# A change to a kernel

A Trainium2 kernel in raw Bass. Each change is traced through the code before it is run; then its result is given, and at the end why.

## The kernel

This version passes the check below. Parts that the changes do not touch are left out, as marked.

~~~python
import concourse.bass as bass
from concourse import mybir
from contextlib import ExitStack
def graph_layer(nc: bass.Bass, x, adj, ln1_g, ln1_b, ln2_g, ln2_b, Wq, bq, Wk, bk, Wv, bv, Wo, bo, W1, b1, W2, b2,
                out):
    fp32 = mybir.dt.float32
    f32r = mybir.dt.float32r
    u8 = mybir.dt.uint8
    ALU = mybir.AluOpType
    ACT = mybir.ActivationFunctionType
    AX = mybir.AxisListType
    GRAPHS, NODES, DIM = x.shape
    FF = W1.shape[1]
    HEADS, DH = 8, DIM // 8
    P = 128
# ... lines 16 to 18 left out
    QSCALE = float(DH) ** -0.5
    KC = DIM // P
    HP = HEADS // 2
    FC = FF // P
    GS = P // NODES
    SL = 4
    TOK = SL * P
    GT = TOK // NODES
    TILES = GRAPHS * NODES // TOK
    UNITS = 3 * KC
    Q0, K0, V0 = 0, KC, 2 * KC
# ... lines 30 to 40 left out
    with ctx:
        def keep(name, shape, dt=fp32):
            return ctx.enter_context(nc.sbuf_tensor(name, shape, dt))
        def sem(name):
            return ctx.enter_context(nc.semaphore(name))
        ident = keep("ident", [P, P])
        ones = keep("ones", [P, P])
        g1_col = keep("g1_col", [P, KC])
        b1n_col = keep("b1n_col", [P, KC])
        g2_col = keep("g2_col", [P, KC])
        b2n_col = keep("b2n_col", [P, KC])
        bq_col = keep("bq_col", [P, KC])
        bk_col = keep("bk_col", [P, KC])
        bv_col = keep("bv_col", [P, KC])
        bh_col = keep("bh_col", [P, FC])
        bo_row = keep("bo_row", [P, DIM])
# ... lines 57 to 70 left out
        def at(name, slot, shape, dt=fp32):
            return nc.alloc_sbuf_tensor_at(name, shape, dt, offset=base + int(slot * CH))
        wq_hi = at("wq_hi", 0, [P, KC, DIM], f32r)
        wq_lo = at("wq_lo", 4, [P, KC, DIM], f32r)
        wk_hi = at("wk_hi", 8, [P, KC, DIM], f32r)
        wk_lo = at("wk_lo", 12, [P, KC, DIM], f32r)
        wv_hi = at("wv_hi", 16, [P, KC, DIM], f32r)
        wv_lo = at("wv_lo", 20, [P, KC, DIM], f32r)
        zT_hi = [at(f"zT_hi{j}", 32 - 8 * j, [P, KC, TOK], f32r) for j in range(2)]
        zT_lo = [at(f"zT_lo{j}", 36 - 8 * j, [P, KC, TOK], f32r) for j in range(2)]
        wo_hi = at("wo_hi", 40, [P, KC, DIM], f32r)
        wo_lo = at("wo_lo", 44, [P, KC, DIM], f32r)
        qT = [at(f"qT{j}", 68 - 12 * j, [P, HP, TOK]) for j in range(2)]
        kT = [at(f"kT{j}", 72 - 12 * j, [P, HP, TOK]) for j in range(2)]
        v = [at(f"v{j}", 76 - 12 * j, [P, SL, DIM]) for j in range(2)]
        xs = at("xs", 80, [P, SL, DIM])
        z = at("z", 84, [P, 2, DIM])
# ... lines 88 to 102 stand in the diff
                at("raw1_3", 36, [P, FF])]
        off1 = at("off1", 97, [P, DIM])
        w2_hi = at("w2_hi", 32, [P, FC, DIM], f32r)
        w2_lo = at("w2_lo", 48, [P, FC, DIM], f32r)
        yT_hi = [at(f"yT_hi{j}", 68 + 8 * j, [P, KC, TOK], f32r) for j in range(2)]
        yT_lo = [at(f"yT_lo{j}", 72 - 8 * j, [P, KC, TOK], f32r) for j in range(2)]
        ys = [at("ys0", 80, [P, SL, DIM]), at("ys1", 86, [P, SL, DIM])]
# ... lines 110 to 112 left out
        raw2 = at("raw2", 96, [P, 2, DIM])
        def bank(name, shape):
            return ctx.enter_context(nc.psum_tensor(name, shape, fp32))
        ps_unit = [bank(f"ps_unit{j}", [P, DIM]) for j in range(2)]
        ps_zT = bank("ps_zT", [P, KC, P])
# ... lines 118 to 123 stand in the diff
        ident_set = sem("ident_set")
        cols_loaded = sem("cols_loaded")
        rows_loaded = sem("rows_loaded")
        raw_loaded = [sem(f"raw_loaded{m}") for m in range(4)]
        w_hi_ready = sem("w_hi_ready")
        w_ready = sem("w_ready")
        bias_mm = sem("bias_mm")
        bias_ready = sem("bias_ready")
# ... lines 132 to 134 left out
        bq_added = sem("bq_added")
# ... lines 136 to 138 left out
        mask_ready = sem("mask_ready")
# ... lines 140 to 147 left out
        unit_done = sem("unit_done")
        unit_out = sem("unit_out")
        s_done = sem("s_done")
# ... lines 151 to 160 left out
        oT_hi_ready = sem("oT_hi_ready")
        oT_ready = sem("oT_ready")
        o_done = sem("o_done")
        xr_ready = sem("xr_ready")
        x1_ready = sem("x1_ready")
        x1_stored = [sem(f"x1_stored{t}") for t in range(SL)]
# ... lines 167 to 172 stand in the diff
        w1_bias_ready = sem("w1_bias_ready")
        raw2_loaded = [sem(f"raw2_loaded{j}") for j in range(2)]
        w2_hi_ready = sem("w2_hi_ready")
        w2_ready = sem("w2_ready")
        y_loaded = [[sem(f"y_loaded{j}_{t}") for t in range(SL)] for j in range(2)]
# ... lines 178 to 189 left out
        LN2 = TILES * SL
        @block.sync
        def _(sp):
            def load_x(i, t):
                if not (isinstance(i, int) and i < 1):
                    sp.wait_ge(z_ready, 4 * (i - 1) + t + 1)
                sp.dma_start(xs[:, t, :], x_v[i, t, :, :]).then_inc(x_loaded[t], 16)
            def load_xr(i, t):
                if not first(i):
                    sp.wait_ge(x1_stored[t], 16 * i)
                sp.dma_start(xr[:, t, :], x_v[i, t, :, :]).then_inc(xr_loaded[t], 16)
# ... lines 201 to 204 left out
            def store_x1(i, t):
                sp.wait_ge(x1_ready, 4 * i + t + 1)
                sp.dma_start(x1_v[i, t, :, :], xr[:, t, :]).then_inc(x1_stored[t], 16)
            for t in range(SL):
                load_x(0, t)
            for c, dst in ((ln1_g, g1_col), (ln1_b, b1n_col), (bq, bq_col), (bk, bk_col), (bv, bv_col)):
                sp.dma_start(dst[:, :], c).then_inc(cols_loaded, 16)
            for m, w in enumerate((Wq, Wk, Wv, Wo)):
                sp.dma_start(raw[m][:, :, :], chunked(w)).then_inc(raw_loaded[m], 16)
            for c, dst in ((ln2_g, g2_col), (ln2_b, b2n_col), (b1, bh_col)):
                sp.dma_start(dst[:, :], c).then_inc(rows_loaded, 16)
            for c, dst in ((bo, bo_row), (b2, by_row)):
                sp.dma_start(dst[:, :], row(c)).then_inc(rows_loaded, 16)
# ... lines 218 to 225 left out
            def attention_tile(i, j, more=True, next_x=True):
                sp.wait_ge(mask_ready, i + 1)
                for t in range(SL):
                    if next_x:
                        load_x(i + 3, t)
                    store_x1(i, t)
                    if more and t:
                        load_xr(i + 1, t - 1)
                if more:
                    load_xr(i + 1, SL - 1)
                if next_x or (isinstance(i, int) and i + 2 < TILES):
                    load_adj(i + 2, j)
            w1_v = W1.rearrange("(c p) n -> c p n", p=P)
            def load_raw1(c):
                sp.dma_start(raw1[c][:, :], w1_v[c, :, :]).then_inc(raw1_loaded[c], 16)
            def load_y(i, j, t):
                if isinstance(i, int) and i < 2:
                    sp.wait_ge(x1_stored[t], 16 * (i + 1))
                    if i == 0:
                        sp.wait_ge(z_ready, LN2)
                else:
                    sp.wait_ge(out_stored[t], 16 * (i - 1))
                sp.dma_start(ys[j][:, t, :], x1_v[i, t, :, :]).then_inc(y_loaded[j][t], 16)
# ... lines 249 to 253 left out
            sp.wait_ge(w_ready, 4 * KC)
            sp.wait_ge(off_ready, 4)
# ... lines 256 to 258 left out
            sp.wait_ge(unit_done, UNITS * (TILES - 1))
# ... lines 260 to 263 left out
            attention_tile(TILES - 2, 0, next_x=False)
            for t in range(SL):
                store_x1(TILES - 1, t)
            for t in range(SL):
                sp.wait_ge(x1_stored[t], 16 * TILES)
            w2_v = W2.rearrange("(c p) n -> c p n", p=P)
            def load_raw2(c):
# ... lines 271 to 277 stand in the diff
            for t in range(SL):
                load_y(1, 1, t)
            for c in range(2, FC):
                load_raw2(c)
            def store_out(i, j, t):
                sp.wait_ge(out_ready, 4 * i + t + 1)
                sp.dma_start(out_v[i, t, :, :], ys[j][:, t, :]).then_inc(out_stored[t], 16)
# ... lines 285 to 296 left out
            for t in range(SL):
                sp.wait_ge(out_stored[t], 16 * TILES)
        @block.gpsimd
        def _(pool):
# ... lines 301 to 303 left out
            pool.memset(ones[:, :], 1.0).then_inc(ident_set, 1)
# ... lines 305 to 307 left out
            def add_chunks(m):
                pool.wait_ge(prod_ready, KC * (m + 1))
                pool.tensor_tensor(prod[:, 0:2, :], prod[:, 0:2, :], prod[:, 2:4, :], ALU.add).then_inc(prod_halved, 1)
                pool.wait_ge(prod_halved, m + 1)
                pool.tensor_tensor(off[:, m, :], prod[:, 0, :], prod[:, 1, :], ALU.add).then_inc(off_ready, 1)
            def norm_power(m, slot):
                pool.wait_ge(moments_ready, m + 1)
                pool.tensor_tensor(var_eps[:, slot, :], moments[:, slot, 1:2], eps[:, :], ALU.add)\
                    .then_inc(vareps_ready, 1)
                pool.wait_ge(vareps_ready, m + 1)
                pool.tensor_tensor(rstd[:, slot, :], var_eps[:, slot, :], neg_half[:, :], ALU.pow)\
                    .then_inc(rstd_ready, 1)
            def add_bias(i, t):
                pool.wait_ge(xr_loaded[t], 16 * (i + 1))
# ... lines 322 to 331 stand in the diff
                    if t < norms:
                        norm_power(4 * (i + 2) + t + 1, (t + 1) % 2)
                    add_bias(i, t)
            with pool.Fori(0, (TILES - 4) // 2) as pair:
                i = 2 * pair
                attention_tile(i)
                attention_tile(i + 1)
            attention_tile(TILES - 4)
            attention_tile(TILES - 3, norms=SL - 1)
            attention_tile(TILES - 2, norms=0)
            def norm_rows(m, i, j, t):
                norm_power(LN2 + m, t % 2)
# ... lines 344 to 352 stand in the diff
                i = 2 * pair
                for j in range(2):
                    for t in range(SL):
                        norm_rows(4 * (i + j) + t, i + j, j, t)
        @block.scalar
        def _(act):
            def cut_hi(w_hi, m, c, g):
                act.activation(w_hi[:, c, :], raw[m][:, c, :], ACT.Copy, scale=g).then_inc(w_hi_ready, 1)
            def out_zT(m, src, hi, t):
                act.wait_ge(zT_done, m + 1)
                act.activation(hi[:, :, t * P:(t + 1) * P], src[:, :, :], ACT.Copy).then_inc(zT_hi_ready, 1)
            def out_unit(i, j, u):
                act.wait_ge(unit_done, UNITS * i + u + 1)
                ps = ps_unit[u % 2]
                if u < K0:
                    ins = act.activation(qT[j][:, u, :], ps[:, :], ACT.Identity, bias=bq_col[:, u:u + 1],
                                         scale=QSCALE)
                elif u < V0:
                    c = u - K0
                    ins = act.activation(kT[j][:, c, :], ps[:, :], ACT.Identity, bias=bk_col[:, c:c + 1])
                else:
                    ins = act.activation(v[j][:, u - V0, :], ps[:, :], ACT.Copy)
                ins.then_inc(unit_out, 1)
            def out_pT(n):
                act.wait_ge(pT_done, n + 1)
                act.activation(probsT[:, :, :], ps_pT[:, :, :], ACT.Copy).then_inc(pT_ready, 1)
            def out_o(n):
                act.wait_ge(pv_done, n + 1)
                for g in range(GS):
                    act.activation(oT_hi[:, :, g * NODES:(g + 1) * NODES],
                                   ps_o[g][:, 0:HP * NODES].rearrange("p (h q) -> p h q", q=NODES), ACT.Copy)\
                       .then_inc(oT_hi_ready, 1)
# ... lines 385 to 393 stand in the diff
                    act.wait_ge(raw_loaded[m], 16)
                cut_hi((wq_hi, wk_hi, wv_hi, wo_hi)[m], m, c, g1_col[:, c:c + 1] if m < 3 else 1.0)
            def weigh(m):
                if m:
                    act.wait_ge(off_ready, m)
# ... lines 399 to 426 stand in the diff
                    if project:
                        out_unit(i + 1, 1 - j, 3 * t)
                    out_o(n)
                    if project or t < SL - 1:
                        exps(n + 1)
                    if project:
                        out_unit(i + 1, 1 - j, 3 * t + 1)
                    if norm:
# ... lines 435 to 440 stand in the diff
                   .then_inc(w1_hi_ready, 1)
            with act.Fori(0, (TILES - 2) // 2) as pair:
# ... lines 443 to 459 stand in the diff
            def gelu(n, c, s):
                act.wait_ge(h_done, n + 1)
                if not (isinstance(n, int) and n < 2):
                    act.wait_ge(h_parts_ready, n - 1)
                act.activation(h[:, s, :], ps_unit[s][:, :], ACT.Gelu, bias=bh_col[:, c:c + 1]).then_inc(h_ready, 1)
            act.wait_ge(o_done, SL * TILES)
            act.wait_ge(w1_ready, KC)
            cut_w2(0)
            act.wait_ge(w1_bias_ready, 1)
# ... lines 469 to 486 left out
        def _(dve):
            def cut_lo(w_hi, w_lo, m, c, g, n):
                dve.wait_ge(w_hi_ready, n + 1)
                dve.scalar_tensor_tensor(out=w_lo[:, c, :], in0=raw[m][:, c, :], scalar=g,
                                         in1=w_hi[:, c, :].bitcast(fp32), op0=ALU.mult, op1=ALU.subtract)\
                   .then_inc(w_ready, 1)
            def row_stats(m, s, rows, behind=None):
                dve.bn_stats(stats[:, s, :], rows).then_inc(stats_ready, 1)
                dve.wait_ge(stats_ready, m + 1)
                if behind is not None:
                    behind()
                dve.bn_aggr(moments[:, s, :], stats[:, s, :]).then_inc(moments_ready, 1)
            def stats_x(i, t, behind=None):
                dve.wait_ge(x_loaded[t], 16 * (i + 1))
                row_stats(4 * i + t, t % 2, xs[:, t, :], behind)
            def normalise(m, s, rows, alternate=False):
                dve.wait_ge(rstd_ready, m + 1)
                if not (isinstance(m, int) and m < 2):
                    dve.wait_ge(zT_done, m - 1 if alternate else m)
                dve.tensor_scalar(z[:, s if alternate else 0, :], rows, moments[:, s, 0:1], rstd[:, s, 0:1], ALU.subtract, ALU.mult)\
                   .then_inc(z_ready, 1)
            def turn(m):
                dve.wait_ge(z_ready, m + 1)
                rows = z[:, 0, :].rearrange("p (c f) -> p c f", f=P)
                for a in range(0, P, 32):
                    for b in range(0, P, 32):
                        ins = dve.transpose(zT[b:b + 32, :, a:a + 32], rows[a:a + 32, :, b:b + 32])
                ins.then_inc(zT_done, 1)
            def lo_zT(m, src, hi, lo, t):
                dve.wait_ge(zT_hi_ready, m + 1)
                cols = slice(t * P, (t + 1) * P)
                dve.tensor_tensor(lo[:, :, cols], src[:, :, :], hi[:, :, cols].bitcast(fp32), ALU.subtract)\
                   .then_inc(zT_ready, 1)
            def make_mask(i, j):
                if isinstance(i, int):
                    dve.wait_ge(adj_loaded[j], 32 * (i // 2 + 1))
                else:
                    dve.wait_ge(adj_loaded[j], 16 * (i - j) + 32)
                dve.tensor_scalar(mask[:, j, :, :], adj_b[:, j, :, :], KEEP, NEG, ALU.mult, ALU.add)\
                   .then_inc(mask_ready, 1)
            def softmax_front(n, i, j, t):
                dve.wait_ge(s_done, n + 1)
                dve.wait_ge(mask_ready, i + 1)
                m = mask[:, j, GS * t:GS * (t + 1), :].rearrange("p (a g) k -> p a g k", a=1)\
                    .to_broadcast([P, HP, GS, NODES])
                dve.tensor_tensor(probs[:, :, :, :], ps_s[:, :, :, :], m, ALU.min).then_inc(masked, 1)
                dve.wait_ge(masked, n + 1)
                p3 = probs[:, :, :, :].rearrange("p h g k -> p (h g) k")
                dve.tensor_reduce(rowmax[:, :], p3, AX.X, ALU.max).then_inc(rowmax_ready, 1)
                dve.wait_ge(rowmax_ready, n + 1)
                dve.tensor_tensor(p3, p3, spread(rowmax), ALU.subtract).then_inc(shifted, 1)
            def spread(rows):
                return rows[:, :].rearrange("p (h a) -> p h a", a=1).to_broadcast([P, GS * HP, NODES])
            def softmax_back(n):
                dve.wait_ge(exp_ready, n + 1)
                p3 = probs[:, :, :, :].rearrange("p h g k -> p (h g) k")
                dve.tensor_reduce(rowsum[:, :], p3, AX.X, ALU.add).then_inc(rowsum_ready, 1)
                dve.wait_ge(rowsum_ready, n + 1)
                dve.reciprocal(rowrec[:, :], rowsum[:, :]).then_inc(rowrec_ready, 1)
                dve.wait_ge(rowrec_ready, n + 1)
                dve.tensor_tensor(p3, p3, spread(rowrec), ALU.mult).then_inc(probs_ready, 1)
            def lo_o(n):
                for g in range(GS):
                    dve.wait_ge(oT_hi_ready, 2 * n + g + 1)
                    cols = slice(g * NODES, (g + 1) * NODES)
                    ins = dve.tensor_tensor(oT_lo[:, :, cols],
                                            ps_o[g][:, 0:HP * NODES].rearrange("p (h q) -> p h q", q=NODES),
                                            oT_hi[:, :, cols].bitcast(fp32), ALU.subtract)
                ins.then_inc(oT_ready, 1)
            def residual(n, t):
# ... lines 557 to 562 stand in the diff
                normalise(t, t % 2, xs[:, t, :], alternate=True)
                if t + 2 < SL:
# ... lines 565 to 606 stand in the diff
                dve.tensor_scalar(off1[:, :], raw1[0][:, quarter], b2n_col[:, 0:1], None, ALU.mult)\
                   .then_inc(off1_step, 1)
                for c in range(1, KC):
                    dve.wait_ge(off1_step, (KC - 1) * t + c)
                    dve.scalar_tensor_tensor(out=off1[:, :], in0=raw1[c][:, quarter], scalar=b2n_col[:, c:c + 1],
                                             in1=off1[:, :], op0=ALU.mult, op1=ALU.add)\
                       .then_inc(off1_ready if c == KC - 1 else off1_step, 1)
            def attention_tile(i, j, project=True, norm=True, more_rows=True, w1_bias=False):
                for t in range(SL):
                    n = 4 * i + t
                    if norm:
                        def rows_now():
                            normalise(n + 2 * SL, t % 2, xs[:, t, :])
                        if t < SL - 1:
                            stats_x(i + 2, t + 1, rows_now)
                        elif more_rows:
                            stats_x(i + 3, 0, rows_now)
# ... lines 624 to 629 stand in the diff
                        else:
                            make_mask(i + 1, 1 - j)
                            softmax_front(n + 1, i + 1, 1 - j, 0)
# ... lines 633 to 642 stand in the diff
                attention_tile(i, 0)
                attention_tile(i + 1, 1)
# ... lines 645 to 659 stand in the diff
                                         in1=w1_hi[:, c, :].bitcast(fp32), op0=ALU.mult, op1=ALU.subtract)\
# ... lines 661 to 679 stand in the diff
                   .then_inc(w2_ready, 1)
            def cut_h(i, c, s):
                n = FC * i + c
                dve.wait_ge(h_ready, n + 1)
                if c == 1 and not first(i):
                    dve.wait_ge(acc_done, SL * i)
                elif c >= 2 or not first(i):
                    dve.wait_ge(mlp_done, (FC - 1) * i + max(c - 1, 0))
# ... lines 688 to 691 left out
            def finish(i, j, t):
                dve.wait_ge(acc_done, 4 * i + t + 1)
                dve.wait_ge(yb_ready, 4 * i + t + 1)
                dve.tensor_tensor(ys[j][:, t, :], ps_acc[t], ys[j][:, t, :], ALU.add).then_inc(out_ready, 1)
# ... lines 696 to 732 left out
        def _(pe):
# ... lines 734 to 737 left out
            def transpose_rows(m, s):
                pe.wait_ge(z_ready, m + 1)
                if not (isinstance(m, int) and m < 1):
                    pe.wait_ge(zT_ready, m)
                for c in range(KC):
                    ins = pe.transpose(ps_zT[:, c, :], z[:, s, c * P:(c + 1) * P], ident[:, :])
                ins.then_inc(zT_done, 1)
            def unit(i, j, u, behind=None):
                if u == 0:
                    pe.wait_ge(zT_ready, 4 * (i + 1))
                if not (isinstance(i, int) and UNITS * i + u < 2):
                    pe.wait_ge(unit_out, UNITS * i + u - 1)
                ps = ps_unit[u % 2][:, :]
                for c in range(KC):
                    if c == KC - 1 and behind is not None:
                        behind()
                    if u < V0:
                        hi, lo = (wq_hi, wq_lo) if u < K0 else (wk_hi, wk_lo)
                        cols = slice(u % KC * P, (u % KC + 1) * P)
                        ins = three(ps, hi[:, c, cols], lo[:, c, cols], zT_hi[j][:, c, :], zT_lo[j][:, c, :],
                                    c == 0, c == KC - 1)
                    else:
                        rows = slice((u - V0) * P, (u - V0 + 1) * P)
                        ins = three(ps, zT_hi[j][:, c, rows], zT_lo[j][:, c, rows], wv_hi[:, c, :], wv_lo[:, c, :],
                                    c == 0, c == KC - 1)
                ins.then_inc(unit_done, 1)
            def await_scores(n, i, t):
                if t == 0:
                    pe.wait_ge(unit_out, UNITS * i + V0)
                if not (isinstance(n, int) and n < 1):
                    pe.wait_ge(masked, n)
            def scores(n, j, t):
                for g in range(GS):
                    tokens = slice((GS * t + g) * NODES, (GS * t + g + 1) * NODES)
                    for hp in range(HP):
                        for e in range(2):
                            rows = slice(e * DH, (e + 1) * DH)
                            ins = pe.matmul(ps_s[rows, hp, g, :], qT[j][rows, hp, tokens], kT[j][rows, hp, tokens],
                                            start=True, stop=True)
                ins.then_inc(s_done, 1)
            def transpose_probs(n):
                pe.wait_ge(probs_ready, n + 1)
                for hp in range(HP):
                    ins = pe.transpose(ps_pT[:, hp, :], probs[:, hp, :, :].rearrange("p g k -> p (g k)"), ident[:, :])
                ins.then_inc(pT_done, 1)
            def await_attend(n, i, t):
                if t == 0:
                    pe.wait_ge(unit_out, UNITS * (i + 1))
                pe.wait_ge(pT_ready, n + 1)
            def attend(n, j, t):
                for g in range(GS):
                    rows = slice(g * NODES, (g + 1) * NODES)
                    for e in range(2):
                        for hp in range(HP):
                            head = 2 * hp + e
                            ins = pe.matmul(ps_o[g][e * DH:(e + 1) * DH, hp * NODES:(hp + 1) * NODES],
                                            v[j][rows, t, head * DH:(head + 1) * DH],
                                            probsT[rows, hp, e * NODES:(e + 1) * NODES], start=True, stop=True)
                ins.then_inc(pv_done, 1)
            def project_out(n):
                pe.wait_ge(oT_ready, n + 1)
                if not (isinstance(n, int) and n < 1):
                    pe.wait_ge(x1_ready, n)
                for c in range(KC):
                    ins = three(ps_x1[:, :], oT_hi[:, c, :], oT_lo[:, c, :], wo_hi[:, c, :], wo_lo[:, c, :],
                                c == 0, c == KC - 1)
                ins.then_inc(o_done, 1)
            def bias_column(m, dst):
                pe.wait_ge(off_ready, m + 1)
                for o in range(KC):
                    ins = pe.matmul(dst[:, o:o + 1], off[:, m, o * P:(o + 1) * P], ones[:, 0:1], start=True,
                                    stop=True)
                ins.then_inc(bias_mm, 1)
            pe.wait_ge(ident_set, 5)
            for t in range(SL):
                transpose_rows(t, t % 2)
            for u in range(UNITS):
# ... lines 815 to 826 stand in the diff
                    scores(0, 0, 0)
                if u == UNITS - 1:
                    pe.wait_ge(off_ready, 4)
                    pe.matmul(ps_x1[:, :], ones[:, :], off[:, 3, :], start=True, stop=True).then_inc(bias_mm, 1)
            pe.wait_ge(bias_ready, 4)
            pe.wait_ge(w_ready, 4 * KC)
            def attention_tile(i, j, project=True, w1_bias=False, y_rows=False):
                for t in range(SL):
                    n = 4 * i + t
                    def awaits():
                        if t < SL - 1:
                            await_scores(n + 1, i, t + 1)
                        elif project:
                            await_scores(n + 1, i + 1, 0)
                        await_attend(n, i, t)
                    transpose_probs(n)
                    if project:
                        unit(i + 1, 1 - j, 3 * t, awaits)
                    elif t < SL - 1:
                        await_scores(n + 1, i, t + 1)
                    if t < SL - 1:
                        scores(n + 1, j, t + 1)
                    elif project:
# ... lines 850 to 868 stand in the diff
                i = 2 * pair
# ... lines 870 to 876 stand in the diff
                    pe.wait_ge(h_ready, n - 1)
                cols = slice(c * P, (c + 1) * P)
                for k in range(KC):
                    ins = three(ps_unit[s][:, :], w1_hi[:, k, cols], w1_lo[:, k, cols], yT_hi[j][:, k, :],
                                yT_lo[j][:, k, :], k == 0, k == KC - 1)
                ins.then_inc(h_done, 1)
            def down(i, n, c, s, weights):
# ... lines 884 to 886 left out
                for t in range(SL):
# ... lines 888 to 890 left out
                    ins = three(ps_acc[t], h_hi[:, s, rows], h_lo[:, s, rows], w2_hi[:, c, :], w2_lo[:, c, :],
                                c == 0, c == FC - 1)
                    if c == FC - 1:
                        ins.then_inc(acc_done, 1)
                if c < FC - 1:
                    ins.then_inc(mlp_done, 1)
            pe.wait_ge(zT_ready, LN2 + SL)
            pe.wait_ge(w1_ready, KC)
            hidden(0, 0, 0, 0)
            hidden(1, 1, 0, 1)
            def mlp_tile(i, j, ahead=True, weights=False):
                for c in range(FC):
                    if c + 2 < FC:
                        hidden(FC * i + c + 2, c + 2, j, c % 2)
                    elif ahead:
                        if c + 2 == FC:
                            pe.wait_ge(zT_ready, LN2 + 4 * (i + 2))
# ... lines 908 to 937 left out
~~~

## The check

Each version is built for the chip and then run in the instruction-level simulator with its race detector on. The run must end, and the outputs must be finite and agree with the reference within bounds. A version can fail by a data race, a semaphore race, a deadlock, NaN or inf, wrong values, a read of memory that it has not written, or a refusal by the build. The simulator fills memory that was never written with NaN and refuses most reads of bytes that still belong to an earlier tile.

## Change 1, to the kernel above

~~~diff
--- before.py
+++ after.py
@@ -88,15 +88,15 @@
         zT = at("zT", 85, [P, KC, P])
         xr = at("xr", 86, [P, SL, DIM])
         probs = at("probs", 90, [P, HP, GS, NODES])
-        probsT = at("probsT", 91, [P, HP, P])
-        oT_hi = at("oT_hi", 92, [P, HP, P], f32r)
-        oT_lo = at("oT_lo", 93, [P, HP, P], f32r)
-        mask = at("mask", 94, [P, 2, GT, NODES])
-        adj_b = at("adj_b", 96, [P, 2, GT, NODES], u8)
+        mask = at("mask", 91, [P, 2, GT, NODES])
+        adj_b = at("adj_b", 93, [P, 2, GT, NODES], u8)
+        probsT = at("probsT", 94, [P, HP, P])
+        oT_hi = at("oT_hi", 95, [P, HP, P], f32r)
+        oT_lo = at("oT_lo", 96, [P, HP, P], f32r)
         raw = [at("raw_q", 48, [P, KC, DIM]), at("raw_k", 52, [P, KC, DIM]), at("raw_v", 56, [P, KC, DIM]),
                at("raw_o", 60, [P, KC, DIM])]
         off = at("off", 64, [P, 4, DIM])
-        prod = at("prod", 90, [P, KC, DIM])
+        prod = at("prod", 94, [P, KC, DIM])
         w1_hi = at("w1_hi", 0, [P, KC, FF], f32r)
         w1_lo = at("w1_lo", 16, [P, KC, FF], f32r)
         raw1 = [at("raw1_0", 48, [P, FF]), at("raw1_1", 52, [P, FF]), at("raw1_2", 32, [P, FF]),
@@ -118,6 +118,7 @@
         ps_s = bank("ps_s", [P, HP, GS, NODES])
         ps_pT = bank("ps_pT", [P, HP, P])
         ps_o = [bank(f"ps_o{g}", [P, DIM]) for g in range(GS)]
+        ps_b1 = ps_o[0][:, HP * NODES:HP * NODES + FC]
         ps_x1 = bank("ps_x1", [P, DIM])
         ps_acc = [ps_s[:, :, :, :].rearrange("p a b c -> p (a b c)"), ps_pT[:, :, :].rearrange("p a b -> p (a b)"),
                   ps_o[0][:, :], ps_o[1][:, :]]
@@ -167,6 +168,7 @@
         raw1_loaded = [sem(f"raw1_loaded{c}") for c in range(KC)]
         off1_step = sem("off1_step")
         off1_ready = sem("off1_ready")
+        w1_scaled = sem("w1_scaled")
         w1_hi_ready = sem("w1_hi_ready")
         w1_ready = sem("w1_ready")
         w1_bias_mm = sem("w1_bias_mm")
@@ -271,7 +273,6 @@
                 if c >= 2:
                     sp.wait_ge(w2_ready, c - 1)
                 sp.dma_start(raw2[:, c % 2, :], w2_v[c, :, :]).then_inc(raw2_loaded[c % 2], 16)
-            sp.wait_ge(mask_ready, TILES)
             sp.wait_ge(w1_bias_mm, 4)
             for c in range(2):
                 load_raw2(c)
@@ -322,10 +323,15 @@
                 pool.tensor_tensor(xr[:, t, :], xr[:, t, :], bo_row[:, :], ALU.add).then_inc(xr_ready, 1)
             for m in range(SL):
                 norm_power(m, m % 2)
-            for m in range(4):
-                add_chunks(m)
-            for m in range(SL, 2 * SL + 1):
-                norm_power(m, m % 2)
+            add_chunks(0)
+            add_chunks(1)
+            norm_power(SL, 0)
+            norm_power(SL + 1, 1)
+            add_chunks(2)
+            norm_power(SL + 2, 0)
+            norm_power(SL + 3, 1)
+            add_chunks(3)
+            norm_power(2 * SL, 0)
             pool.wait_ge(bias_ready, 4)
             def attention_tile(i, norms=SL):
                 for t in range(SL):
@@ -344,9 +350,15 @@
                 pool.wait_ge(z_ready, LN2 + m + 1)
                 pool.tensor_tensor(ys[j][:, t, :], ys[j][:, t, :], by_row[:, :], ALU.add).then_inc(yb_ready, 1)
             pool.wait_ge(rows_loaded, 16 * 5)
-            for t in range(SL):
+            norm_rows(0, 0, 0, 0)
+            for t in range(SL - 1):
                 add_bias(TILES - 1, t)
-                norm_rows(t, 0, 0, t)
+                if t == SL - 2:
+                    add_bias(TILES - 1, SL - 1)
+                norm_rows(t + 1, 0, 0, t + 1)
+            pool.wait_ge(w1_hi_ready, KC)
+            pool.tensor_tensor(w1_lo[:, KC - 1, :], raw1[KC - 1][:, :], w1_hi[:, KC - 1, :].bitcast(fp32), ALU.subtract)\
+                .then_inc(w1_ready, 1)
             for t in range(SL):
                 norm_rows(4 + t, 1, 1, t)
             with pool.Fori(1, TILES // 2) as pair:
@@ -385,9 +397,6 @@
             def exps(n):
                 act.wait_ge(shifted, n + 1)
                 act.activation(probs[:, :, :, :], probs[:, :, :, :], ACT.Exp).then_inc(exp_ready, 1)
-            for t in range(SL):
-                out_zT(t, ps_zT, zT_hi[0], t)
-            act.wait_ge(cols_loaded, 16 * 5)
             def cut(k):
                 m, c = k // KC, k % KC
                 if c == 0:
@@ -399,28 +408,34 @@
                 for c in range(KC):
                     act.activation(prod[:, c, :], raw[m][:, c, :], ACT.Copy,
                                    scale=(b1n_col if m < 3 else bv_col)[:, c:c + 1]).then_inc(prod_ready, 1)
-            for k in range(2 * KC):
+            for t in range(SL):
+                out_zT(t, ps_zT, zT_hi[0], t)
+                if t == 0:
+                    act.wait_ge(cols_loaded, 16 * 5)
+                cut(t)
+            weigh(0)
+            for k in range(KC, 2 * KC):
                 cut(k)
-                if k == KC - 1:
-                    weigh(0)
             weigh(1)
             for u in range(UNITS):
                 if u == 0 or u == K0:
                     act.wait_ge(bias_ready, 1 + u // KC)
                 out_unit(0, 0, u)
-                if u < 2 * KC:
+                if u >= 7 and u < 7 + SL:
+                    out_zT(u - 7 + SL, ps_zT, zT_hi[1], u - 7)
+                if u < 4:
                     cut(2 * KC + u)
                 if u == 2:
-                    act.wait_ge(raw_loaded[2], 16)
                     weigh(2)
-                if u == 7:
+                if 4 <= u < 6:
+                    cut(2 * u + 4)
+                    cut(2 * u + 5)
+                if u == 6:
                     act.wait_ge(bias_ready, 3)
                     weigh(3)
-                if u >= V0:
-                    out_zT(SL + u - V0, zT, zT_hi[1], u - V0)
             exps(0)
             act.wait_ge(bias_ready, 4)
-            def attention_tile(i, j, project=True, norm=True):
+            def attention_tile(i, j, project=True, norm=True, weights=False):
                 for t in range(SL):
                     n = 4 * i + t
                     out_pT(n)
@@ -435,6 +450,13 @@
                         out_zT(n + 2 * SL, zT, zT_hi[j], t)
                     if project:
                         out_unit(i + 1, 1 - j, 3 * t + 2)
+                    if weights and t == 2:
+                        act.wait_ge(unit_done, UNITS * (i + 1) + K0)
+                        cut_w1(0)
+                    if weights and t == 3:
+                        cut_w1(1)
+                        act.wait_ge(unit_done, UNITS * (i + 1) + V0)
+                        cut_w1(2)
             def cut_w1(c):
                 act.wait_ge(raw1_loaded[c], 16)
                 act.activation(w1_hi[:, c, :], raw1[c][:, :], ACT.Copy, scale=g2_col[:, c:c + 1])\
@@ -443,17 +465,23 @@
                 i = 2 * pair
                 attention_tile(i, 0)
                 attention_tile(i + 1, 1)
-            attention_tile(TILES - 2, 0, norm=False)
             act.wait_ge(rows_loaded, 16 * 5)
-            act.wait_ge(unit_done, UNITS * TILES)
+            attention_tile(TILES - 2, 0, norm=False, weights=True)
+            act.wait_ge(s_done, SL * (TILES - 1))
+            out_zT(LN2, ps_zT, yT_hi[0], 0)
             for t in range(SL):
                 n = 4 * (TILES - 1) + t
                 out_pT(n)
                 out_o(n)
                 if t < SL - 1:
                     exps(n + 1)
-                out_zT(LN2 + t, ps_zT, yT_hi[0], t)
-                cut_w1(t)
+                    out_zT(LN2 + t + 1, ps_zT, yT_hi[0], t + 1)
+                if t == 0:
+                    act.wait_ge(off1_ready, 4)
+                    act.activation(raw1[KC - 1][:, :], raw1[KC - 1][:, :], ACT.Copy, scale=g2_col[:, KC - 1:KC])\
+                       .then_inc(w1_scaled, 1)
+                    act.wait_ge(w1_scaled, 1)
+                    act.activation(w1_hi[:, KC - 1, :], raw1[KC - 1][:, :], ACT.Copy).then_inc(w1_hi_ready, 1)
             def cut_w2(c):
                 act.wait_ge(raw2_loaded[c % 2], 16 * (c // 2 + 1))
                 act.activation(w2_hi[:, c, :], raw2[:, c % 2, :], ACT.Copy).then_inc(w2_hi_ready, 1)
@@ -557,6 +585,15 @@
                 dve.wait_ge(o_done, n + 1)
                 dve.wait_ge(xr_ready, n + 1)
                 dve.tensor_tensor(xr[:, t, :], ps_x1[:, :], xr[:, t, :], ALU.add).then_inc(x1_ready, 1)
+            def cut(k):
+                m, c = k // KC, k % KC
+                hi, lo = ((wq_hi, wq_lo), (wk_hi, wk_lo), (wv_hi, wv_lo), (wo_hi, wo_lo))[m]
+                if c == 0:
+                    dve.wait_ge(raw_loaded[m], 16)
+                cut_lo(hi, lo, m, c, g1_col[:, c:c + 1] if m < 3 else 1.0, k)
+            def add_bias(m, col, ps):
+                dve.wait_ge(bias_mm, m + 1)
+                return dve.tensor_tensor(col[:, :], ps, col[:, :], ALU.add)
             stats_x(0, 0)
             stats_x(0, 1)
             for t in range(SL):
@@ -565,42 +602,49 @@
                     stats_x(0, t + 2)
                 if t:
                     lo_zT(t - 1, ps_zT, zT_hi[0], zT_lo[0], t - 1)
+                if t == 1:
+                    dve.wait_ge(cols_loaded, 16 * 5)
+                if 0 < t < SL - 1:
+                    cut(t - 1)
+            cut(2)
             lo_zT(SL - 1, ps_zT, zT_hi[0], zT_lo[0], SL - 1)
-            dve.wait_ge(cols_loaded, 16 * 5)
-            for k in range(4 * KC):
-                m, c = k // KC, k % KC
-                if c == 0:
-                    dve.wait_ge(raw_loaded[m], 16)
-                hi, lo = ((wq_hi, wq_lo), (wk_hi, wk_lo), (wv_hi, wv_lo), (wo_hi, wo_lo))[m]
-                cut_lo(hi, lo, m, c, g1_col[:, c:c + 1] if m < 3 else 1.0, k)
-                if k == 2 * KC - 1:
-                    dve.wait_ge(bias_mm, 1)
-                    dve.tensor_tensor(bq_col[:, :], ps_s[:, 0, 0, 0:KC], bq_col[:, :], ALU.add)\
-                       .then_inc(bq_added, 1)
-                    dve.wait_ge(bq_added, 1)
-                    dve.tensor_scalar(bq_col[:, :], bq_col[:, :], QSCALE, None, ALU.mult).then_inc(bias_ready, 1)
-                    dve.wait_ge(bias_mm, 2)
-                    dve.tensor_tensor(bk_col[:, :], ps_pT[:, 0, 0:KC], bk_col[:, :], ALU.add).then_inc(bias_ready, 1)
-                if k == 3 * KC - 1:
-                    dve.wait_ge(bias_mm, 3)
-                    dve.tensor_tensor(bv_col[:, :], ps_o[0][:, 0:KC], bv_col[:, :], ALU.add)\
-                       .then_inc(bias_ready, 1)
+            for k in range(3, 2 * KC):
+                cut(k)
+            add_bias(0, bq_col, ps_s[:, 0, 0, 0:KC]).then_inc(bq_added, 1)
+            dve.wait_ge(bq_added, 1)
+            dve.tensor_scalar(bq_col[:, :], bq_col[:, :], QSCALE, None, ALU.mult).then_inc(bias_ready, 1)
+            add_bias(1, bk_col, ps_pT[:, 0, 0:KC]).then_inc(bias_ready, 1)
             stats_x(1, 0)
-            for t in range(SL):
-                if t < SL - 1:
-                    stats_x(1, t + 1)
+            stats_x(1, 1)
+            for k in range(2 * KC, 3 * KC):
+                cut(k)
+            for t in range(SL):
+                normalise(SL + t, t % 2, xs[:, t, :], alternate=True)
+                if t + 2 < SL:
+                    stats_x(1, t + 2)
+                if t == 1:
+                    add_bias(2, bv_col, ps_o[0][:, 0:KC]).then_inc(bias_ready, 1)
+                    for k in range(3 * KC, 4 * KC):
+                        cut(k)
+                if t == 3:
+                    make_mask(0, 0)
+                    softmax_front(0, 0, 0, 0)
+                if t:
+                    lo_zT(SL + t - 1, ps_zT, zT_hi[1], zT_lo[1], t - 1)
+            softmax_back(0)
+            stats_x(2, 0)
+            lo_zT(2 * SL - 1, ps_zT, zT_hi[1], zT_lo[1], SL - 1)
+            dve.wait_ge(rows_loaded, 16 * 5)
+            add_bias(3, bo_row, ps_x1[:, :]).then_inc(bias_ready, 1)
+            def stats_y(i, j, t, behind=None):
+                if isinstance(i, int):
+                    dve.wait_ge(y_loaded[j][t], 16 * (i // 2 + 1))
                 else:
-                    stats_x(2, 0)
-                normalise(SL + t, t % 2, xs[:, t, :])
-                turn(SL + t)
-                lo_zT(SL + t, zT, zT_hi[1], zT_lo[1], t)
-            make_mask(0, 0)
-            softmax_front(0, 0, 0, 0)
-            softmax_back(0)
-            dve.wait_ge(rows_loaded, 16 * 5)
-            dve.wait_ge(bias_mm, 4)
-            dve.tensor_tensor(bo_row[:, :], ps_x1[:, :], bo_row[:, :], ALU.add).then_inc(bias_ready, 1)
+                    dve.wait_ge(y_loaded[j][t], 8 * (i - j) + 16)
+                row_stats(LN2 + 4 * i + t, t % 2, ys[j][:, t, :], behind)
             def weigh_w1(t):
+                for c in range(KC):
+                    dve.wait_ge(raw1_loaded[c], 16)
                 if t:
                     dve.wait_ge(w1_bias_mm, t)
                 quarter = slice(t * DIM, (t + 1) * DIM)
@@ -624,6 +668,9 @@
                         else:
                             rows_now()
                         turn(n + 2 * SL)
+                    if w1_bias and t == SL - 1:
+                        stats_y(0, 0, 0)
+                        normalise(LN2, 0, ys[0][:, 0, :], alternate=True)
                     if project or t < SL - 1:
                         if t < SL - 1:
                             softmax_front(n + 1, i, j, t + 1)
@@ -633,10 +680,12 @@
                     lo_o(n)
                     if project or t < SL - 1:
                         softmax_back(n + 1)
+                    if w1_bias:
+                        weigh_w1(t)
                     if norm:
                         lo_zT(n + 2 * SL, zT, zT_hi[j], zT_lo[j], t)
-                    if w1_bias:
-                        weigh_w1(t)
+                    if w1_bias and t == SL - 1:
+                        lo_zT(LN2, ps_zT, yT_hi[0], yT_lo[0], 0)
                     residual(n, t)
             with dve.Fori(0, (TILES - 4) // 2) as pair:
                 i = 2 * pair
@@ -645,15 +694,7 @@
             attention_tile(TILES - 4, 0)
             attention_tile(TILES - 3, 1, more_rows=False)
             dve.wait_ge(rows_loaded, 16 * 5)
-            for c in range(KC):
-                dve.wait_ge(raw1_loaded[c], 16)
             attention_tile(TILES - 2, 0, norm=False, w1_bias=True)
-            def stats_y(i, j, t, behind=None):
-                if isinstance(i, int):
-                    dve.wait_ge(y_loaded[j][t], 16 * (i // 2 + 1))
-                else:
-                    dve.wait_ge(y_loaded[j][t], 8 * (i - j) + 16)
-                row_stats(LN2 + 4 * i + t, t % 2, ys[j][:, t, :], behind)
             def cut_w1(c):
                 dve.wait_ge(w1_hi_ready, c + 1)
                 dve.scalar_tensor_tensor(out=w1_lo[:, c, :], in0=raw1[c][:, :], scalar=g2_col[:, c:c + 1],
@@ -661,19 +702,24 @@
                    .then_inc(w1_ready, 1)
             last = TILES - 1
             dve.wait_ge(w1_bias_mm, 4)
-            dve.tensor_tensor(bh_col[:, :], ps_zT[:, 0, 0:FC], bh_col[:, :], ALU.add).then_inc(w1_bias_ready, 1)
+            dve.tensor_tensor(bh_col[:, :], ps_b1[:, :], bh_col[:, :], ALU.add).then_inc(w1_bias_ready, 1)
+            dve.wait_ge(unit_done, UNITS * TILES)
             for t in range(SL):
                 n = 4 * last + t
-                stats_y(0, 0, t)
                 if t < SL - 1:
                     softmax_front(n + 1, last, last % 2, t + 1)
-                normalise(LN2 + t, t % 2, ys[0][:, t, :], alternate=True)
-                lo_o(n)
+                    lo_o(n)
+                    softmax_back(n + 1)
+                    stats_y(0, 0, t + 1)
+                    normalise(LN2 + t + 1, (t + 1) % 2, ys[0][:, t + 1, :], alternate=True)
+                else:
+                    cut_w1(2)
+                    lo_o(n)
+                if t < 2:
+                    cut_w1(t)
                 if t < SL - 1:
-                    softmax_back(n + 1)
-                lo_zT(LN2 + t, ps_zT, yT_hi[0], yT_lo[0], t)
+                    lo_zT(LN2 + t + 1, ps_zT, yT_hi[0], yT_lo[0], t + 1)
                 residual(n, t)
-                cut_w1(t)
             def cut_w2(c):
                 dve.wait_ge(w2_hi_ready, c + 1)
                 dve.tensor_tensor(w2_lo[:, c, :], raw2[:, c % 2, :], w2_hi[:, c, :].bitcast(fp32), ALU.subtract)\
@@ -815,12 +861,14 @@
                 if u % KC == 0:
                     pe.wait_ge(w_ready, KC * (u // KC + 1))
                 unit(0, 0, u)
-                if u == 0:
+                if u == 1:
                     bias_column(0, ps_s[:, 0, 0, :])
-                if u == 1:
+                if u == 3:
                     bias_column(1, ps_pT[:, 0, :])
-                if u == 5:
+                if u == 6:
                     bias_column(2, ps_o[0])
+                if 7 <= u < 7 + SL:
+                    transpose_rows(SL + u - 7, (u - 7) % 2)
                 if u == 8:
                     pe.wait_ge(bias_ready, 1)
                     await_scores(0, 0, 0)
@@ -850,19 +898,23 @@
                         scores(n + 1, 1 - j, 0)
                     if not project:
                         await_attend(n, i, t)
+                        if t == 0:
+                            pe.wait_ge(w1_bias_ready, 1)
                     attend(n, j, t)
                     if project:
                         unit(i + 1, 1 - j, 3 * t + 1)
                         unit(i + 1, 1 - j, 3 * t + 2)
+                    if w1_bias and t == SL - 1:
+                        transpose_rows(LN2, 0)
+                    project_out(n)
                     if w1_bias:
                         bias_w1(t)
-                    if y_rows:
-                        transpose_rows(LN2 + t, t % 2)
-                    project_out(n)
+                    if y_rows and t < SL - 1:
+                        transpose_rows(LN2 + t + 1, (t + 1) % 2)
             def bias_w1(t):
                 pe.wait_ge(off1_ready, t + 1)
                 for f in range(KC):
-                    ins = pe.matmul(ps_zT[:, 0, KC * t + f:KC * t + f + 1], off1[:, f * P:(f + 1) * P], ones[:, 0:1],
+                    ins = pe.matmul(ps_b1[:, KC * t + f:KC * t + f + 1], off1[:, f * P:(f + 1) * P], ones[:, 0:1],
                                     start=True, stop=True)
                 ins.then_inc(w1_bias_mm, 1)
             with pe.Fori(0, (TILES - 2) // 2) as pair:
@@ -870,7 +922,6 @@
                 attention_tile(i, 0)
                 attention_tile(i + 1, 1)
             attention_tile(TILES - 2, 0, w1_bias=True)
-            pe.wait_ge(w1_bias_ready, 1)
             attention_tile(TILES - 1, 1, project=False, y_rows=True)
             def hidden(n, c, j, s):
                 if not (isinstance(n, int) and n < 2):
~~~

### Trace

1. Hunks in order.
- SBUF: `mask` moves to slot 91, `adj_b` 93, `probsT` 94, `oT_hi` 95, `oT_lo` 96, `prod` 94.
- `ps_b1` is columns 256..271 of `ps_o[0]`. `w1_scaled` is new.
- SP drops `wait_ge(mask_ready, TILES)` before `load_raw2`.
- Pool interleaves `add_chunks` with `norm_power`, reorders the last `add_bias` calls and computes `w1_lo[:, 3]`.
- ACT reorders its prologue, moves `cut_w1(0..2)` into tile TILES-2 and scales chunk 3 in place.
- DVE sends tile 1 rows through `ps_zT`, moves `make_mask(0,0)` and the first y row earlier, and moves the `raw1_loaded` waits into `weigh_w1`.
- PE shifts the bias columns, transposes rows 4..7, targets `ps_b1` and moves the `w1_bias_ready` wait.

2. Sizes. DIM=512, KC=4, HP=4, DH=64. `ps_s` [P,4,GS,NODES] and heads on 64-row halves give NODES=64, GS=2, GT=8. One slot is 2 KiB.
- `mask` is 2·8·64·4 = 4096 B, slots 91-92. `adj_b` is 1024 B at 93. `prod` covers 94-97.
- `off1` is at 97 and `raw2` at 96-97. `zT` at 85 is `z[:, 1]`.
- `raw2` no longer covers `adj_b`, so the `mask_ready` wait had nothing left to protect there.

3. `raw2[:, 0]` is now slot 96, which is `oT_lo`. Is the load ordered against the last attention tile?
- SP first runs `store_x1(TILES-1, t)`, which waits `x1_ready >= 4*(TILES-1)+t+1`.
- `residual` follows `o_done`, and `o_done` follows `project_out`'s read of `oT_lo`. The last store therefore closes it.
- Slot 97 is closed by `w1_bias_mm >= 4`.

4. `prod` against `probsT` and `oT`.
- `out_pT(0)` follows `act.wait_ge(bias_ready, 4)`, which needs `bias_mm` 4, then `off_ready` 4, so `add_chunks(3)` is done.
- `lo_o(0)` waits on `oT_hi_ready`, which comes later still.
- `probs`, `mask` and `adj_b` now lie outside `prod`, so the early `softmax_front(0)` is free of it.

5. Prologue progress.
- ACT: `out_zT(t)` then `cut(t)`. DVE at t=1: `lo_zT(0)`, `cut(0)`. At t=2: `lo_zT(1)`, `cut(1)`. At t=3: `lo_zT(2)`. Then `cut(2)`, `lo_zT(3)`. `transpose_rows(t)` needs `zT_ready` t, and each is supplied.
- PE `unit(2)` needs `unit_out` 1, which needs `bias_ready` 1. That needs `bias_column(0)`, issued after u=1.
- `out_unit(4)` needs `bias_ready` 2, from `bias_column(1)` after u=3. PE unit 4 needs only `w_ready` 8 and `unit_out` 3.
- Pool `norm_power(4)`, `(5)` need `stats_x(1,0)`, `(1,1)`, which come after the two bias adds. `add_chunks(2)` follows `weigh(2)` at ACT u=2. `bias_column(2)` after u=6 is then met.
- DVE `cut(8..11)` needs ACT u<4.
- ACT's cut order is 8..11, 12, 13, 14, 15, so the `w_hi_ready` counts match k+1.

6. Rows 4..7.
- `normalise(4)` waits `zT_done` 3 and `normalise(5)` waits 4. `stats_x(1,2)` and `(1,3)` follow.
- At t=1, `add_bias(2)` waits `bias_mm` 3, given at PE u=6. Then `cut(12..15)` and `lo_zT(4)`.
- `out_zT(4)` is at ACT u=7, after u=6's `bias_ready` 3. PE runs `transpose_rows(4)` at u=7.
- PE u=8 runs `transpose_rows(5)`, which needs `zT_ready` 5, then `scores(0)`.
- `normalise(6)` needs `norm_power(6)` after `add_chunks(2)`, and `zT_done` 5. `normalise(7)` needs `zT_done` 6 from u=8.
- `softmax_front(0)` has `s_done` 1. `lo_zT(6)` follows PE u=9.
- `softmax_back(0)` needs `exps(0)`, after ACT u=11, and so `out_zT(7)` and `transpose_rows(7)`. That needs `zT_ready` 7, given by `lo_zT(6)`.
- `unit(11)` needs only `unit_out` 10. `add_chunks(3)` precedes `norm_power(8)`. No cycle forms.
- `zT_hi[1]` (24-27) and `zT_lo[1]` (28-31) overlap no raw buffer.

7. `z` slot 0 in tile 0. `normalise(8)` waits `zT_done` 8, so both PE reads of `z` are done. `turn(8)` writes slot 85 after `z_ready` 9. ACT's `out_zT(8)` waits 9, and the ordering holds.

8. `w1_hi` (0-15) overwrites wq and wk, with chunks 0 to 2 inside tile TILES-2.
- Chunk 0 is slots 0-3 (`wq_hi`) and chunk 1 is 4-7 (`wq_lo`). Both follow `unit_done >= UNITS*(i+1)+4`.
- Chunk 2 is 8-11 (`wk_hi`), after +8.
- Chunk 3 is 12-15 (`wk_lo`), after the same ACT wait.
- `w1_lo` (16-31) covers wv and `zT[1]`. DVE waits `unit_done >= UNITS*TILES` first.
- Pool's `w1_lo[:, 3]` is 28-31, which is `zT_lo[1]`, read by the V units. Pool waits `w1_hi_ready` 4, given after `out_pT(4*last)`. That transpose follows the last unit in PE order, and the Trainium skill's PSUM page says matmuls complete in program order.
- The in-place scale of `raw1[3]` waits `off1_ready` 4, after the last `weigh_w1` read. `w1_scaled` orders the reread.
- `w1_ready` gets 3 from DVE and 1 from Pool, and both waiters want 4. Pool's operands are all in SBUF.

9. The first y row inside tile TILES-2.
- `stats_y(0,0,0)` needs `load_y(0,0,0)`. Its issue point lies in lines left out.
- Pool `norm_rows(0)` follows the tile's `add_bias` calls.
- `transpose_rows(LN2)` needs `z_ready` LN2+1, given before DVE's `softmax_front`.
- `yT_hi[0]` is 68-71 (`qT[0]`) and `yT_lo[0]` is 72-75 (`kT[0]`). The last reader is `scores(4*(TILES-1)-1)`, whose count is `SL*(TILES-1)`. ACT waits exactly that.
- DVE `lo_zT(LN2)` needs ACT to finish tile TILES-2, including `out_unit(11)`. That does not depend on `residual(n)`.

10. Bank of `ps_b1`, shared with `ps_o[0]`. The Trainium skill's PSUM page counts two engines on one bank as a collision even on disjoint columns.
- `bias_w1(t)` follows `project_out(n)`, which waited `oT_ready` n+1. `lo_o(n)` and `out_o(n)` have therefore finished reading.
- The next reader, `out_o(n+1)`, waits `pv_done`, which PE gives later.
- `start=True` clears the written-bits but not the data, so columns 256.. survive `attend`, which writes 0..255.
- DVE reads `ps_b1` after `w1_bias_mm` 4. The next PE write, `attend(4*last)`, waits `w1_bias_ready`.
- ACT's previous `out_o` was complete before `lo_o`.
- `bias_column(2)` and the `bv_col` add precede `attend(0)` through `bias_ready` 4.

11. `off1` reuse. `weigh_w1(t)` waits `w1_bias_mm` t. `bias_w1(t-1)` comes after `project_out(n-1)`, which needs only `lo_o(n-1)` and `residual(n-2)`. Both precede it on DVE.

12. Last tile.
- DVE t=0: `normalise(LN2+1)` needs Pool's `norm_rows(1)`, after `add_bias(last,0)`. That needs `xr` reloaded after `residual` of slot 0, which is long done.
- PE runs `project_out(n)`, then `transpose_rows(LN2+1)`. `project_out(n+1)` needs `residual(n)`, after `lo_zT(LN2+1)`. ACT's `out_zT(LN2+1)` needs only that transpose.
- `cut_w1(0)` and `cut_w1(1)` have their counts.
- `add_bias(last,3)` needs `residual(4*last-1)`, which is done. `moments` slots alternate behind `rstd_ready`.

13. Semaphore counts. `bias_ready` rises to 4 from one engine in order, and the `bias_mm` order is 0, 1, 2, 3. `zT_done` changes producer only across ordering waits. `rows_loaded` 80 is the full count.

14. Weighing. No cycle or unordered pair follows from the printed lines. The riskiest new access is `bias_w1` writing `ps_b1` in the bank of `ps_o[0]`. It is closed by `pe.wait_ge(oT_ready, n + 1)` and `pe.wait_ge(w1_bias_ready, 1)`. The remaining risk is SP's unprinted load placement. The forecast is a pass.

Verdict before the run: it passes the check (chance of passing: 66 in 100).

### Result

The version passed the check.

## Why change 1 passed

A near version failed with a data race:

~~~text
PsumBankConflict: PSUM bank conflict (core 0): PE WRITE(ps_o0) and the earlier DVE READ(ps_o0) both use PSUM bank 5, partitions 0-31, and nothing orders them: the earlier instruction is DVE instruction #1715 and engine PE is only synchronized with DVE instructions through #1710.
Prior Instruction I-2813 : DVE TensorTensor wait:S[oT_hi_ready]>=115 out=[dt.float32r@oT_lo_76_set:[[512, 128], [128, 4], [1, 64]]] in=[dt.float32@ps_o0_set:[[512, 128], [1, 256]], dt.float32@oT_hi_75_set:[[512, 128], [128, 4], [1, 64]]] op=AluOpType.subtract 
[cut]
~~~

From that version to this one:

~~~diff
--- before.py
+++ after.py
@@ -899,13 +899,15 @@
                     if not project:
                         await_attend(n, i, t)
+                        if t == 0:
+                            pe.wait_ge(w1_bias_ready, 1)
                     attend(n, j, t)
                     if project:
                         unit(i + 1, 1 - j, 3 * t + 1)
                         unit(i + 1, 1 - j, 3 * t + 2)
-                    if w1_bias and t:
-                        bias_w1(t - 1)
                     if w1_bias and t == SL - 1:
                         transpose_rows(LN2, 0)
                     project_out(n)
+                    if w1_bias:
+                        bias_w1(t)
                     if y_rows and t < SL - 1:
                         transpose_rows(LN2 + t + 1, (t + 1) % 2)
@@ -921,5 +923,4 @@
                 attention_tile(i + 1, 1)
             attention_tile(TILES - 2, 0, w1_bias=True)
-            bias_w1(SL - 1)
             attention_tile(TILES - 1, 1, project=False, y_rows=True)
             def hidden(n, c, j, s):
~~~

The weakest place is `ps_b1`, columns 256..271 of `ps_o[0]`, the bank that `out_o` and `lo_o` read. The Trainium skill's PSUM page gives the rule: two engines on one bank and quadrant collide even on disjoint columns. The message agrees.

`bias_w1(t)` follows `project_out(n)`, whose `pe.wait_ge(oT_ready, n + 1)` is met by the increment on the last instruction of `lo_o(n)`. `lo_o` itself waits on `oT_hi_ready`, so ACT's reads are covered as well.

The near version issued `bias_w1(t - 1)` after `attend(n, j, t)` and before `project_out(n)`, while `lo_o(n)` was free to read the bank. The message names that read: DVE, `oT_lo` from `ps_o0`, `oT_hi_ready` >= 115, which is `2 * n + g + 1` with g=0, n=57. 57 mod 4 gives t=1, the first trip on which `w1_bias and t` holds. The later PE instruction is cut; it is likely the first matmul of `bias_w1(0)`. The matmuls into `ps_zT` in the earlier kernel never shared this bank.

Hunk 1 also adds `pe.wait_ge(w1_bias_ready, 1)`, which keeps the last tile's first `attend` off the bank until DVE has read `ps_b1`. That conflict on its own: not run. The chip: not run.

The trace in hindsight. The forecast was right. Step 10 decided it: it placed `bias_w1(t)` behind `oT_ready` n+1 and ahead of the `pv_done` that `out_o(n+1)` waits for, and the last tile's `attend` behind `w1_bias_ready`; the near version lacked the last two. Step 2 inferred the sizes and the slot width from shapes, since the shape of `x` and the slot width's defining line are not printed. Step 9 and step 14 left the issue point of `load_y(0, 0, 0)` open; the pass settles that it causes no deadlock or race in the simulator. Step 12 leaves out that its y rows need `load_y(0, 0, 1)` to `load_y(0, 0, 3)`, whose issue points are unprinted too; the SP waits behind its `xr` reload, in `load_xr` and `store_x1`, are printed.

To carry over. When a change carves a small PSUM output out of spare columns of a bank already in use, place each new matmul between the bank's readers: find the wait on the last reader's increment before the write, the next reader's wait on an increment given after the write, and the wait on the new reader before the first write that follows its read.
